# A change to a kernel

A Trainium2 kernel in raw Bass. Each change is traced through the code before it is run; then its result is given, and at the end why.

## The inputs

From the reference program:

~~~python
kernel_name = 'mk_adj_ffn_d2_adj_r2_a0d0bd'
~~~

The reference program's inputs, by name, type and shape:

~~~text
x: float32 [5000, 128]
adj: float32 [5000, 5000]
L0_gnn_h0: float32 [5000, 128]
L0_gnn_y: float32 [5000, 16]
L0_ffn_Wr: float32 [128, 8]
L0_ffn_W1s: float32 [128, 512]
L0_ffn_b1s: float32 [512]
L0_ffn_W2s: float32 [512, 128]
L0_ffn_b2s: float32 [128]
L0_ffn_W1p: float32 [8, 128, 512]
L0_ffn_b1p: float32 [8, 512]
L0_ffn_W2p: float32 [8, 512, 128]
L0_ffn_b2p: float32 [8, 128]
L1_gnn_weight: float32 [257, 128]
L1_gnn_bias: float32 [128]
L1_ffn_gate_w: float32 [128, 8]
L1_ffn_gate_b: float32 [8]
L1_ffn_W1: float32 [8, 128, 256]
L1_ffn_b1: float32 [8, 256]
L1_ffn_W2: float32 [8, 256, 128]
L1_ffn_b2: float32 [8, 128]
~~~

## The kernel

This version passes the check below. Parts that the changes do not touch are left out, as marked.

~~~python
from contextlib import ExitStack
import numpy as np
import concourse.bass as bass
from concourse import mybir
ALU = mybir.AluOpType
ACT = mybir.ActivationFunctionType
F32 = mybir.dt.float32
F32R = mybir.dt.float32r
BF16 = mybir.dt.bfloat16
U32 = mybir.dt.uint32
AX = mybir.AxisListType
N = 5000
P = 128
D = 128
CW = 512
CH = -(-N // CW)
NB = CH * CW // P
TB = CW // P
CLS = 16
E = 8
ALPHA = 0.1
L1_EPS = 1e-12
# ... lines 23 to 31 stand in the diff
ADJ_BUFS = 5
H_BUFS = 3
ABS_BUFS = 8
GROUPS = P // 32
HID = (4, 2)
TILE = CW
REGION = CH * CW
TILES = (2 * CH * CW + E * (TILE - 1)) // TILE
SLOTS = E * REGION + TILE
LAST_ROW = E * REGION
ROW = D + 2
IDC, WTC = D, D + 1
XT_BUFS, WB_BUFS, YO_BUFS, YIN_BUFS = 4, 3, 2, 4
# ... lines 45 to 50 stand in the diff
Z_AT = {"bias": 1, "edge": 2, "aux": 3, "turn_aux": 7, "copy_aux": 9, "product": 10, "aggregate": 1, "residual": 11,
        "stats": 12, "var": 13, "power": 14, "norm": 16, "turn": 18, "copy": 19, "router": 20, "logits": 21,
        "top": (23, 25, 27), "exp": (23, 25, 27, 29), "weights": 33, "rank": 29, "place": 31, "scatter": 36}
def plain(k, b):
    return isinstance(k, int) and k == 0 or b % 4 == 3
# ... lines 56 to 62 left out
def kernel_body(nc, x_t, adj_in, adj_out, h0_t, y_t, wr0, w1s, b1_0, w2s, b2_0,
# ... lines 64 to 66 left out
    def sb(name, shape, dt=F32):
        t = ctx.enter_context(nc.sbuf_tensor(name, shape, dt))
        place[name] = nc.sbuf_base - int(np.prod(shape[1:])) * mybir.dt.size(dt)
        return t
    def over(name, shape, dt, old, offset=0):
        return nc.alloc_sbuf_tensor_at(name, shape, dt, offset=place[old] + offset)
    def psum(name):
        return ctx.enter_context(nc.psum_tensor(name, [P, CW], F32))
    def sem(name):
        return ctx.enter_context(nc.semaphore(name))
# ... lines 77 to 79 left out
    stage = sb("stage", [P, CH * CW])
    ymov = sb("ymov", [P, 2, CW], F32R)
    ring = sb("ring", [P, 5, LB * CW])
# ... lines 83 to 94 left out
    xnfh = sb("xnfh", [P, CW], F32R)
    xnfl = sb("xnfl", [P, CW], F32R)
# ... lines 97 to 104 stand in the diff
    wlow = over("wlow", [P, 4 * CW], F32R, "xt")
    xnh = ysta[:].rearrange("p (b d) -> p b d", b=NB)
# ... lines 107 to 112 left out
    y_last = ring[:].rearrange("p l n -> p (l n)").rearrange("p (j c n) -> p j c n", j=CH, c=2)
# ... lines 114 to 119 left out
    ones = sb("ones", [P, P])
    groups = sb("groups", [P, 1])
    ones_row = ones[0:1, :]
# ... lines 123 to 132 left out
    mv = sb("mv", [P, NB, 2])
    vareps = sb("vareps", [P, NB])
# ... lines 135 to 142 stand in the diff
    ex = sb("ex", [P, TB, E])
    lg2 = sb("lg2", [P, TB, E])
# ... lines 145 to 179 left out
    abank = psum("agg")
    ubank = [psum("u0"), psum("u1")]
    dbank = [psum("d0"), psum("d1")]
    misc = psum("misc")
    rows_dram = nc.dram_tensor("rows_scratch", [SLOTS, ROW], F32, kind="Internal").ap()
# ... lines 185 to 192 left out
    up_high, up_split = sem("up_high"), sem("up_split")
    b2_turned, b2_copied, b2_written = sem("b2_turned"), sem("b2_copied"), sem("b2_written")
    high_written, low_written, rest_written = sem("high_written"), sem("low_written"), sem("rest_written")
    small_landed = sem("small_landed")
    yraw_landed = [sem(f"yraw_landed{i}") for i in range(3)]
# ... lines 198 to 210 stand in the diff
    rowsum_made, rl_chain = sem("rowsum_made"), sem("rl_chain")
    ffn_up, ffn_gelu, ffn_down, ffn_added = sem("ffn_up"), sem("ffn_gelu"), sem("ffn_down"), sem("ffn_added")
# ... lines 213 to 216 left out
    rows_nulled = [sem(f"rows_nulled{i}") for i in range(3)]
# ... lines 218 to 235 left out
    def wait(eng, s, value):
        if isinstance(value, int) and value <= 0:
            return
        eng.wait_ge(s, value)
    def carry(eng, s):
        eng.sem_inc(s, 1)
    def cols(chunk):
        return bass.ds(chunk * CW, CW)
# ... lines 244 to 253 stand in the diff
        for k in range(3):
            iteration(k, True, k >= 1)
        with eng.Fori(3, CH) as k:
            iteration(k, True, True)
        iteration(CH, False, True)
    def split_low(eng, low, raw, high):
        return eng.tensor_tensor(low, raw, high.bitcast(F32), ALU.subtract)
# ... lines 261 to 274 stand in the diff
    def up_weights(i):
        if i == 0:
            return ffn[:], ws1h[:], ws1l[:]
        n = i - 1 if i <= E else i - 1 - E
        at, low = slice(n * CW, (n + 1) * CW), slice(n % 4 * CW, (n % 4 + 1) * CW)
        return stage[:, at], whigh[:, at], wlow[:, low]
    def tile_layer(t):
        return 0 if t < TILES else 1
    def tile_part(t, what, hb=0):
        hid = HID[tile_layer(t)]
        at, n = {"high": (hb * D, D), "low": ((hid + hb) * D, D), "down": ((2 * hid + hb) * D, D),
                 "bias2": (3 * hid * D, D), "bias1": ((3 * hid + 1) * D + hb, 1)}[what]
        part = wb[:, t % WB_BUFS, at:at + n]
        return part if what in ("high", "low") else part.bitcast(F32)
    def tile_count(i, last):
        return len(range(i, last, YO_BUFS))
    def load_back(eng, dst, layer, j, landed):
        eng.dma_start(dst, y_dram[layer].rearrange("(c p b) d -> p c (b d)", c=2, p=P)[:, :, j * TB * D:(j + 1) * TB * D]
                      ).then_inc(landed, 16)
    block = ctx.enter_context(nc.Block())
    @block.sync
# ... lines 296 to 323 stand in the diff
                             ).then_inc(ymov_landed, 16)
        def load_y(first, last, landed):
            n = (last - first) * YP
            dst = hflat[:, 0:YP] if first == 0 else stage[:, (first - 1) * YP:(last - 1) * YP]
            for g in range(4):
# ... lines 329 to 344 stand in the diff
        sp.dma_start(wr[:, 0, :], wr0).then_inc(small_landed, 16)
# ... lines 346 to 357 stand in the diff
                    sp.dma_start(stage[:, 0:E * CW].rearrange("p (e f) -> p e f", e=E), w1p.rearrange("e d f -> d e f")
# ... lines 359 to 375 stand in the diff
            wait(sp, ids_made, t - XT_BUFS + 1)
            wait(sp, yo_made, t - XT_BUFS + 1)
            sp.dma_start(xt[:, t % XT_BUFS, :, :],
                         rows_dram[bass.ds(row, TILE), :].rearrange("(p q) d -> p q d", q=TB)
# ... lines 380 to 382 left out
            sp.dma_start(wb[:, t % WB_BUFS, 0:BLOB[layer]].bitcast(F32),
                         blob_dram[layer][bass.ds(e, 1)].rearrange("o p f -> (o p) f")
                         ).then_inc(wb_landed[t % WB_BUFS], 16)
        def z_load(k, l):
# ... lines 387 to 394 stand in the diff
        sp.wait_ge(abs_made, CH * NB)
        sp.dma_start(wgs, wg[0:2 * D, :].rearrange("(g d) o -> d g o", g=2)).then_inc(graph_weights_landed, 16)
# ... lines 397 to 411 left out
        for l in range(5, LOADS):
            z_load(0, l)
        with sp.Fori(1, CH) as k:
            for l in range(LOADS):
# ... lines 416 to 430 left out
    def _(pe):
        def transposes(src, done):
            for t in range(TB):
                last = pe.transpose(misc[:, t * P:(t + 1) * P], src(t), ident[:])
            last.then_inc(done, 1)
        def shared_up(j, hb):
# ... lines 437 to 439 left out
            at, u = slice(hb * P, (hb + 1) * P), ubank[0]
# ... lines 441 to 455 left out
        def router(S, j, which):
            wait(pe, S["xnf_made"], j + 1)
            for t in range(TB):
                last = pe.matmul(misc[:, t * E:(t + 1) * E], xnf[:, t * P:(t + 1) * P], wr[:, which, :],
# ... lines 460 to 464 left out
        def count_ranks(g):
            wait(pe, oh_made, g + 1)
            flat = oh[:].rearrange("p t e -> p (t e)")
            pe.matmul(misc[:, 0:TB * E], upper[:], flat, start=True, stop=False, skip_group_check=True)
            for d in range(1, TB):
                pe.matmul(misc[:, d * E:TB * E], every[:], flat[:, 0:(TB - d) * E], start=False, stop=False,
                          skip_group_check=True)
            for t in range(TB):
                last = pe.matmul(misc[:, TB * E:(TB + 1) * E], every[:], oh[:, t, :], start=False, stop=t == TB - 1,
                                 skip_group_check=True)
            last.then_inc(rank_made, 1)
        def turn_b2():
            pe.wait_ge(consts_set, 1)
            pe.wait_ge(small_landed, 16 * 7)
            pe.transpose(ubank[0][0:1 + E, 0:P], b2[:], ident[:])
            pe.transpose(ubank[0][0:E, P:2 * P], b2z[:], ident[:]).then_inc(b2_turned, 1)
        def a_iteration(k, agg, mid, run_ffn):
            S = SA
            for s in range(STEPS):
                if agg and s < NB:
                    if s == 0:
                        wait(pe, ymov_landed, 64 * (k + 1))
                    if isinstance(k, int) and k == 0 and s % Y_BLOCKS == 0:
                        pe.wait_ge(y_split, s // Y_BLOCKS + 1)
                    wait(pe, m_made, k * NB + s - 1)
                    pe.matmul(sbank[s % 2][:], ysta[:, s * P:(s + 1) * P], ymov[:, k % 2, :],
                              start=True, stop=True).then_inc(s_made, 1)
                if run_ffn:
                    if isinstance(k, int) and k == 2 and s == 0:
                        pe.wait_ge(up_split, 1)
                        pe.wait_ge(weights_landed, 16)
                        pe.wait_ge(b2_copied, 1)
                    if s in A_AT["up"]:
                        shared_up(k - 2, A_AT["up"].index(s))
                if agg and LAG <= s < NB + LAG:
# ... lines 500 to 502 left out
                    if isinstance(k, int) and k == 0 and b % 2 == 0:
                        pe.wait_ge(xn_ready, b // 2 + 1)
                    wait(pe, m_made, k * NB + b + 1)
                    pe.matmul(abank[:], xn[:, b, :], m[:, b % M_BUFS, :], start=b == 0, stop=b == NB - 1
                              ).then_inc(S["agg_blocks"], 1)
                if run_ffn and s in A_AT["down"]:
                    shared_down(k - 2, A_AT["down"].index(s))
# ... lines 510 to 516 stand in the diff
                    wait(pe, posn_read, j)
                    for t in range(TB):
# ... lines 519 to 527 stand in the diff
                    turn_norm(S, k - 1)
                if mid and s == A_AT["router"]:
# ... lines 530 to 532 left out
        def add_abs(k, g):
            wait(pe, abs_made, k * NB + (g + 1) * GROUPS)
            if g == 0:
                wait(pe, abs_copied, k)
            for i in range(GROUPS):
# ... lines 538 to 543 stand in the diff
            wait(pe, tile_low, t)
            for q in range(TB):
                last = pe.transpose(sbank[0][:, q * P:(q + 1) * P], xt[:, t % XT_BUFS, q, 0:D], ident[:])
            last.then_inc(tile_turned, 1)
        def tile_up_part(t, hb):
            n = hidden_before(t) + hb
            u = ubank[n % 2]
            if hb == 0:
# ... lines 552 to 557 stand in the diff
        def tile_down_part(t, hb):
            n, hid = hidden_before(t) + hb, HID[tile_layer(t)]
# ... lines 560 to 584 left out
        def z_iteration(k, agg, mid):
            S = SZ
            for s in range(STEPS):
                if agg and LAG <= s < NB + LAG:
# ... lines 589 to 591 left out
                    if isinstance(k, int) and k == 0 and b % TB == 0:
                        pe.wait_ge(back_made, b // TB + 1)
                    if isinstance(k, int) and k == 1 and b == 0:
                        pe.wait_ge(back_low, CH)
                        pe.wait_ge(back_high, CH)
                    if plain(k, b):
                        l = b // LB
                        wait(pe, ring2_landed[l % 5], 16 * (k * (LOADS // 5) + l // 5 + 1))
                        pe.matmul(abank[:], xn[:, b, :], ring[:, l % 5, b % LB * CW:(b % LB + 1) * CW],
# ... lines 601 to 613 left out
                if mid and s == Z_AT["product"]:
# ... lines 615 to 617 left out
                    if isinstance(k, int) and k == 1:
                        pe.wait_ge(graph_weights_landed, 48)
                    for t in range(TB):
                        pe.matmul(misc[:, t * P:(t + 1) * P], auxf[:, t * P:(t + 1) * P], wgs[:, 0, :],
                                  start=True, stop=False)
                        last = pe.matmul(misc[:, t * P:(t + 1) * P], aggf[:, t * P:(t + 1) * P], wgs[:, 1, :],
                                         start=False, stop=True)
                    last.then_inc(S["agg_turned"], 1)
                if mid and s == Z_AT["turn"]:
# ... lines 627 to 634 left out
    def _(act):
        def y_high_copy(c):
            act.wait_ge(yraw_landed[min(c, 2)], 16 * 4)
            raw, at = y_piece(c)
# ... lines 639 to 656 stand in the diff
        def store_high(layer):
            f = HID[layer] * D
# ... lines 659 to 661 left out
        def store_low(layer, half):
            f = HID[layer] * D
            experts = slice(4 * half, 4 * half + 4) if layer == 0 else slice(0, E)
            act.wait_ge(up_split, (5 + 4 * half, 1 + E + 4)[layer])
# ... lines 666 to 678 left out
        def copy_b2():
            act.wait_ge(b2_turned, 1)
            act.copy(b2rows[:, 0, :], ubank[0][0:1 + E, 0:P])
            act.copy(b2rows[0:E, 1, :], ubank[0][0:E, P:2 * P]).then_inc(b2_copied, 1)
# ... lines 683 to 685 left out
        def copy_norm(S, j, g):
            wait(act, S["xnc_turned"], j + 1)
            wait(act, S["router_made"], j)
            if S is SA:
                wait(act, xnf_split, j)
            act.copy(xnf[:], misc[:]).then_inc(S["xnf_made"], 1)
            act.copy(xrow[:, :, 1, 0:D], xrow[:, :, 0, 0:D]).then_inc(row_doubled, 1)
        def a_iteration(k, agg, mid, run_ffn):
            j = k - 1
            for s in range(STEPS):
                if isinstance(k, int) and k == 0:
                    if s % Y_BLOCKS == 0 and s // Y_BLOCKS + 1 < Y_PIECES:
                        y_high_copy(s // Y_BLOCKS + 1)
                if isinstance(k, int) and k == 1:
# ... lines 700 to 715 left out
                if isinstance(k, int) and k == 2:
                    if s == 2:
                        act.wait_ge(up_split, 1 + E)
                        act.dma_start(stage[:, 0:E * HID[1] * D].rearrange("p (e f) -> p e f", e=E),
# ... lines 720 to 723 left out
                    if 14 <= s < 18:
                        up_high_copy(1 + E + s - 14)
# ... lines 726 to 732 stand in the diff
                    wait(act, SA["agg_turned"], j)
                    act.copy(aggf[:], abank[:]).then_inc(SA["aggf_made"], 1)
                if mid and s == 1:
# ... lines 736 to 741 stand in the diff
                    wait(act, ffn_down, i * HID[0] + (1 if hb >= H_BUFS else 0))
                    act.activation(h[:, hb % H_BUFS, :], ubank[0][:], ACT.Gelu, bias=b1[:, hb:hb + 1]
                                   ).then_inc(ffn_gelu, 1)
                if agg and 1 <= s <= NB:
                    b = s - 1
                    wait(act, m_made, k * NB + b + 1)
                    if b % GROUPS == 0:
                        wait(act, abs_added, k * (NB // GROUPS) + b // GROUPS + 1 - ABS_BUFS // GROUPS)
                    act.activation(mabs[:, b % ABS_BUFS, :], m[:, b % M_BUFS, :], ACT.Abs).then_inc(abs_made, 1)
                if mid and s == A_AT["copy"]:
                    copy_norm(SA, j, j)
                if mid and s == A_AT["high"]:
# ... lines 754 to 756 left out
                    act.copy(xnfh[:], xnf[:]).then_inc(xnf_high, 1)
# ... lines 758 to 760 left out
        def tile_high_part(t):
            act.wait_ge(tile_turned, t + 1)
            wait(act, tile_up, hidden_before(t))
            act.copy(xnfh[:], sbank[0][:]).then_inc(tile_high, 1)
        def run_tiles(first, last):
            tile_high_part(first)
            for t in range(first, last):
                for hb in range(HID[tile_layer(t)]):
# ... lines 769 to 771 left out
                    act.activation(h[:, n % H_BUFS, :], ubank[n % 2][:], ACT.Gelu, bias=tile_part(t, "bias1", hb)
# ... lines 773 to 777 left out
        def z_iteration(k, agg, mid):
            j = k - 1
            for s in range(STEPS):
                if isinstance(k, int) and k == 0 and s % TB == 2 and s // TB < CH:
                    c = s // TB
                    act.wait_ge(back_made, c + 1)
                    act.copy(xnh[:, c * TB:(c + 1) * TB, :], xn[:, c * TB:(c + 1) * TB, :]).then_inc(back_high, 1)
                if isinstance(k, int) and k == 1 and s == 0:
                    act.wait_ge(SA["mid_chain"], 4 * CH)
                if agg and s < NB and not plain(k, s):
                    l, i = s // LB, split_at(s)
                    if s % LB == 0:
                        wait(act, ring2_landed[l % 5], 16 * (k * (LOADS // 5) + l // 5 + 1))
                    if i >= ADJ_BUFS:
                        wait(act, SZ["agg_blocks"], k * NB + split_block(i - ADJ_BUFS) + 1)
                    elif not (isinstance(k, int) and k == 1):
                        wait(act, SZ["agg_blocks"], (k - 1) * NB + split_block(i - ADJ_BUFS + SPLITS) + 1)
                    act.copy(adj_part(0, s), ring[:, l % 5, (s % LB) * CW:(s % LB + 1) * CW]
                             ).then_inc(adj_high, 1)
                if mid and s == Z_AT["aggregate"]:
                    wait(act, SZ["agg_blocks"], k * NB)
                    wait(act, SZ["agg_turned"], j)
                    act.copy(aggf[:], abank[:]).then_inc(SZ["aggf_made"], 1)
                if mid and s == Z_AT["aux"]:
                    wait(act, aux_turned, j)
                    act.copy(aux[:], xn[:, blks(j), :]).then_inc(aux_made, 1)
                if mid and s == Z_AT["copy_aux"]:
                    wait(act, aux_turned, j + 1)
                    wait(act, SZ["agg_turned"], j)
                    act.copy(auxf, misc[:]).then_inc(auxf_made, 1)
# ... lines 808 to 821 left out
    def _(dve):
# ... lines 823 to 827 left out
        def norm_var(at, chain, done, var_ready):
            dve.wait_ge(chain, done + 1)
# ... lines 830 to 833 left out
            dve.wait_ge(chain, done + 2)
            dve.tensor_scalar(vareps[:, at:at + TB], mv[:, at:at + TB, 1], LN_EPS, None, ALU.add
                              ).then_inc(var_ready, 1)
        def norm_apply(at, src, dst, rstd_ready, count, done):
            dve.wait_ge(rstd_ready, count)
# ... lines 839 to 841 left out
            last.then_inc(done, 1)
# ... lines 843 to 846 left out
        def router_logits(S, j, biased):
            wait(dve, S["router_made"], j + 1)
            wait(dve, weights_made, CH + j if S is SZ else j)
            v = misc[:, 0:TB * E].rearrange("p (t e) -> p t e", t=TB)
            if biased:
                dve.tensor_tensor(lg[:], v, gateb[:], ALU.add).then_inc(S["router_chain"], 1)
# ... lines 853 to 855 left out
            dve.tensor_reduce(red2[:], lg[:], AX.X, ALU.max).then_inc(S["router_chain"], 1)
# ... lines 857 to 859 left out
        def top_two(S, j, g, part):
            count = [(0, 4, 6)[part]]
            def step(ins):
                count[0] += 1
                ins.then_inc(S["top_chain"], 1)
                dve.wait_ge(S["top_chain"], TOP_STEPS * j + count[0])
# ... lines 866 to 873 left out
            elif part == 1:
                wait(dve, ex2_made, j if S is SA else CH)
                dve.tensor_reduce(top2[:], lg2[:], AX.X, ALU.max).then_inc(top2_made, 1)
# ... lines 877 to 885 left out
        def row_weights(S, j, g):
            steps = 2 if S is SA else 4
            count = [0]
            def step(ins):
                count[0] += 1
                ins.then_inc(S["weight_chain"], 1)
                dve.wait_ge(S["weight_chain"], steps * j + count[0])
            for c in range(2):
                dve.tensor_copy(xrow[:, :, c, IDC], tokid[:, c, blks(j)])
            if S is SA:
# ... lines 896 to 899 left out
                dve.tensor_tensor(xrow[:, :, 1, WTC], ex2[:], red2[:], ALU.mult).then_inc(weights_made, 1)
            else:
# ... lines 902 to 908 left out
                dve.tensor_tensor(xrow[:, :, 1, WTC], ex2[:], red2[:], ALU.mult).then_inc(weights_made, 1)
        def place_rows(g):
# ... lines 911 to 916 left out
            dve.tensor_tensor(base[:], misc[:, TB * E:(TB + 1) * E], base[:], ALU.add).then_inc(posn_read, 1)
# ... lines 918 to 935 left out
        def make_table(layer):
# ... lines 937 to 954 left out
            dve.tensor_reduce(tile_e[:], passed, AX.X, ALU.add)
            step(dve.tensor_tensor(shifted, passed, over_tiles(shift[:, 0, :]), ALU.mult))
            step(dve.tensor_reduce(tile_row[:], shifted, AX.X, ALU.add))
            step(dve.scalar_tensor_tensor(tile_row[:], tiles[:], float(TILE), tile_row[:], ALU.mult, ALU.add))
            dve.tensor_scalar(table[:, layer, 0, :], tile_row[:], float(LAST_ROW), None, ALU.min)
            dve.tensor_scalar(table[:, layer, 1, :], tile_e[:], float(E - 1), None, ALU.min).then_inc(table_made, 1)
            step(dve.tensor_tensor(passed, passed, over_tiles(shift[:, 1, :]), ALU.mult))
            step(dve.tensor_reduce(tile_end[:], passed, AX.X, ALU.add))
            step(dve.tensor_tensor(tile_end[:], tile_end[:], tile_row[:], ALU.subtract))
            step(dve.tensor_scalar(tile_end[:], tile_end[:], base[:, 0:1], None, ALU.add))
            step(dve.tensor_tensor(drop[:], inner[:].unsqueeze(1).to_broadcast([P, TILES, TB]),
                                   tile_end[:].unsqueeze(2).to_broadcast([P, TILES, TB]), ALU.is_ge))
            step(dve.tensor_scalar(drop[:], drop[:], NO_ROW, None, ALU.mult))
# ... lines 968 to 971 left out
        def tile_out(t):
            buf, layer = t % YO_BUFS, tile_layer(t)
            yb = (ffn, term)[t % 2]
            dve.wait_ge(tile_down, hidden_before(t + 1))
            wait(dve, yo_made, t - 1)
            dve.tensor_tensor(yb[:].rearrange("p (q d) -> p q d", q=TB), dbank[t % 2][:].rearrange("p (q d) -> p q d", q=TB),
                              tile_part(t, "bias2").unsqueeze(1).to_broadcast([P, TB, D]), ALU.add).then_inc(yb_made, 1)
            wait(dve, y_scattered[buf], 16 * TB * (t // YO_BUFS))
            dve.tensor_tensor(ids[:, buf, :], xt[:, t % XT_BUFS, :, IDC], drop[:, t % TILES, :], ALU.add
                              ).then_inc(ids_made, 1)
            dve.wait_ge(yb_made, t + 1)
            dve.tensor_tensor(yo[:, buf, :, :], yb[:].rearrange("p (q d) -> p q d", q=TB),
                              xt[:, t % XT_BUFS, :, WTC:WTC + 1].to_broadcast([P, TB, D]), ALU.mult).then_inc(yo_made, 1)
# ... lines 985 to 990 left out
        def input_stats(i, part):
            if part == 0:
                dve.wait_ge(x_landed[i], 16)
            for b in (i * 10 + 2 * part, i * 10 + 2 * part + 1):
                last = dve.bn_stats(stats0[:, b, :], xres[:, b, :])
            if part == 4:
                last.then_inc(setup_chain, 1)
        def input_var(i):
            piece = slice(i * 10, i * 10 + 10)
# ... lines 1000 to 1004 left out
            dve.tensor_scalar(vareps[:, piece], mv[:, piece, 1], LN_EPS, None, ALU.add).then_inc(setup_chain, 1)
        def input_norm(i, part):
            dve.wait_ge(setup_rstd, i + 1)
            for b in (i * 10 + 2 * part, i * 10 + 2 * part + 1):
                last = dve.tensor_scalar(xn[:, b, :], xres[:, b, :], mv[:, b, 0:1], rstd[:, b:b + 1],
                                         ALU.subtract, ALU.mult)
# ... lines 1011 to 1015 left out
        def up_low(i):
            raw, high, low = up_weights(i)
            dve.wait_ge(up_high, i + 1)
            if i > 4:
# ... lines 1020 to 1025 stand in the diff
        input_var(0)
        def a_iteration(k, agg, mid, run_ffn):
            S, at = SA, A_AT
            for s in range(STEPS):
                if isinstance(k, int) and k == 0:
# ... lines 1031 to 1038 left out
                if isinstance(k, int) and k == 1 and 24 <= s <= 24 + E:
# ... lines 1040 to 1044 left out
                if isinstance(k, int) and k == 2 and 18 <= s < 22:
                    if s == 18:
                        dve.wait_ge(upz_landed, 16)
                    up_low(1 + E + s - 18)
# ... lines 1049 to 1096 stand in the diff
                    dve.scalar_tensor_tensor(xres[:, blks(j), :], aux[:], ALPHA, xres[:, blks(j), :], ALU.mult, ALU.add
                                             ).then_inc(S["mid_chain"], 1)
# ... lines 1099 to 1101 left out
                    for t in range(TB):
                        row = rows_of(j)(t)
                        last = dve.scalar_tensor_tensor(row, misc[:, t * P:(t + 1) * P], rinv[:, t:t + 1], row,
                                                        ALU.mult, ALU.add)
# ... lines 1106 to 1116 left out
                if run_ffn and s == at["add"]:
# ... lines 1118 to 1120 left out
                    dve.tensor_tensor(xres[:, blks(i), :], xres[:, blks(i), :],
                                      dbank[0][:].rearrange("p (t d) -> p t d", t=TB), ALU.add).then_inc(ffn_added, 1)
# ... lines 1123 to 1131 left out
        def back_add(c):
# ... lines 1133 to 1135 left out
            for i in range(2):
                if i:
                    dve.wait_ge(back_chain, 4 * c + 1)
                dve.tensor_tensor(xs, xs, y_back[:, c % YIN_BUFS, i, :].rearrange("p (t d) -> p t d", t=TB), ALU.add
# ... lines 1140 to 1149 left out
        def z_iteration(k, agg, mid):
            S, at = SZ, Z_AT
            for s in range(STEPS):
                if isinstance(k, int) and k == 0:
# ... lines 1154 to 1163 left out
                if agg and s < NB and not plain(k, s):
                    l = s // LB
                    if s % LB == 0:
                        wait(dve, ring2_landed[l % 5], 16 * (k * (LOADS // 5) + l // 5 + 1))
# ... lines 1168 to 1177 left out
                if mid and s == at["edge"]:
                    j = k - 1
                    wait(dve, S["mid_chain"], 5 * j + 1)
                    for t in range(TB):
                        row = rows_of(j)(t)
                        last = dve.scalar_tensor_tensor(row, wedge, redge[:, bass.ds(j * TB + t, 1)], row,
# ... lines 1184 to 1216 left out
    def _(pool):
# ... lines 1218 to 1226 left out
        def input_power(i):
            pool.wait_ge(setup_chain, 3 * i + 3)
            piece = slice(i * 10, i * 10 + 10)
            pool.tensor_tensor(rstd[:, piece], vareps[:, piece], mhalf[:, piece], ALU.pow).then_inc(setup_rstd, 1)
# ... lines 1231 to 1243 left out
        def power(at, var_ready, done, count):
            wait(pool, var_ready, count)
            pool.tensor_tensor(rstd[:, at:at + TB], vareps[:, at:at + TB], mhalf[:, 0:TB], ALU.pow).then_inc(done, 1)
        def scatter_rows(layer, g, i):
            t, c = divmod(i, 2)
            if i == 0:
# ... lines 1250 to 1252 left out
                if layer == 0 and isinstance(g, int) and g < 2:
                    pool.wait_ge(rows_nulled[g], 16 * (1 + E if g == 0 else E))
                elif layer == 0:
                    wait(pool, rows_nulled[2], 16 * E * (g - 1))
# ... lines 1257 to 1260 left out
        def scatter_tile(t):
            layer, buf = tile_layer(t), t % YO_BUFS
            pool.wait_ge(yo_made, t + 1)
            for q in range(TB):
                pool.indirect_dma_start(
                    out=y_dram[layer], out_offset=bass.IndirectOffsetOnAxis(ap=ids[:, buf, q:q + 1], axis=0),
                    in_=yo[:, buf, q, :], in_offset=None, bounds_check=2 * P * NB - 1, oob_is_err=False
                    ).then_inc(y_scattered[buf], 16)
# ... lines 1269 to 1308 left out
def kernel(**inputs):
# ... lines 1310 to 1318 left out
    def columns(v):
# ... lines 1320 to 1350 left out
    for name, v in arrays.items():
        feed[f"in_{name}"] = np.ascontiguousarray(v)
        args.append(nc.dram_tensor(f"in_{name}", v.shape, _mybir.dt.from_np(v.dtype), kind="ExternalInput").ap())
    args.append(nc.dram_tensor("out_x", [P, NB, D], _mybir.dt.float32, kind="ExternalOutput").ap())
# ... lines 1355 to 1358 left out
~~~

## The check

Each version is built for the chip and then run in the instruction-level simulator with its race detector on. The run must end, and the outputs must be finite and agree with the reference within bounds. A version can fail by a data race, a semaphore race, a deadlock, NaN or inf, wrong values, a read of memory that it has not written, or a refusal by the build. The simulator fills memory that was never written with NaN and refuses most reads of bytes that still belong to an earlier tile.

## Change 1, to the kernel above

~~~diff
--- before.py
+++ after.py
@@ -23,9 +23,6 @@
 LN_EPS = 1e-5
 LB = 4
 LOADS = NB // LB
-DEFER = 2
-XPER = DEFER * NB // (CH - DEFER)
-XB = XPER // DEFER
 LAG = 2
 STEPS = NB + LAG + 1
 M_BUFS = 4
@@ -45,6 +42,34 @@
 NO_ROW = 1e9
 FAR = 1e30
 BLOB = tuple(4 * D * hid - D * hid + D + hid for hid in HID)
+def pairs_of(k):
+    if k < 2:
+        return list(range(k + 1))
+    n = CH - 2
+    half = [n // 2] if k - 2 < n // 2 else []
+    return sorted([0, 1, k] + [(k - 2 + d) % n + 2 for d in list(range(1, n // 2)) + half])
+PAIRS = [pairs_of(k) for k in range(CH)]
+def load_order():
+    loads, held, number = [], {}, {}
+    for k in range(CH):
+        for i in range(LOADS):
+            for out in (False, True):
+                l = i
+                if out and k == 0:
+                    l = i - 2
+                if out and l not in PAIRS[k]:
+                    continue
+                if out:
+                    turn, slots = sum(1 for ld in loads if ld[2] and (ld[0] > 2) == (k > 2)), (2, 3, 5, 6) if k > 2 else (2, 3)
+                else:
+                    turn, slots = (l, (0, 1, 4, 3)) if k == 0 else ((k - 1) * LOADS + l, (0, 1, 4))
+                slot = slots[turn % len(slots)]
+                number[slot] = number.get(slot, 0) + 1
+                loads.append((k, l, out, slot, number[slot], held.get(slot)))
+                held[slot] = (k, l, out)
+    return loads
+LOAD_ORDER = load_order()
+LOAD_AT = {(k, l, out): (slot, 16 * n) for k, l, out, slot, n, _ in LOAD_ORDER}
 A_AT = {"aggregate": 0, "residual": 9, "stats": 10, "var": 11, "power": 12, "norm": 13, "turn": 16, "copy": 17,
         "router": 19, "logits": 20, "top": (21, 22, 23), "weights": 26, "rank": 25, "place": 27, "scatter": 29,
         "high": 38, "low": 40, "up": (2, 11, 20, 29), "down": (4, 13, 22, 31), "add": 33}
@@ -97,8 +122,7 @@
     ffn = sb("ffn", [P, CW])
     term = sb("term", [P, CW])
     aux = sb("aux", [P, TB, D])
-    junk = sb("junk", [P, 2, CW], BF16)
-    late = ring[:, 4, :].rearrange("p (b g n) -> p b g n", b=2, g=2)
+    edge_cols = ffn
     xnl = over("xnl", [P, CH * CW], F32R, "stage")
     hflat = h[:].rearrange("p b n -> p (b n)")
     whigh = over("whigh", [P, E * CW], F32R, "wb")
@@ -135,8 +159,8 @@
     rstd = sb("rstd", [P, NB])
     mhalf = sb("mhalf", [P, NB])
     redge = sb("redge", [P, NB])
-    rpart = sb("rpart", [P, NB])
-    xpart = sb("xpart", [P, XPER])
+    rpart = sb("rpart", [P, CH, NB])
+    esum = sb("esum", [P, NB])
     rl = sb("rl", [P, TB])
     rinv = sb("rinv", [P, TB])
     lg = sb("lg", [P, TB, E])
@@ -198,13 +222,12 @@
     y_high, y_split = sem("y_high"), sem("y_split")
     ymov_landed = sem("ymov_landed")
     dve_carried, pool_carried, sp_carried = sem("dve_carried"), sem("pool_carried"), sem("sp_carried")
-    act_carried = sem("act_carried")
     setup_chain, setup_rstd = sem("setup_chain"), sem("setup_rstd")
     xn_ready = sem("xn_ready")
-    ring_landed = [sem(f"ring_landed{i}") for i in range(4)]
+    ring_landed = [sem(f"ring_landed{i}") for i in range(7)]
     ring2_landed = [sem(f"ring2_landed{i}") for i in range(5)]
-    late_landed = [sem(f"late_landed{i}") for i in range(2)]
-    late_read, edges_read, redge_chain = sem("late_read"), sem("edges_read"), sem("redge_chain")
+    edges_read, redge_chain = sem("edges_read"), sem("redge_chain")
+    cols_added, cols_copied, cols_turned, cols_made = sem("cols_added"), sem("cols_copied"), sem("cols_turned"), sem("cols_made")
     abs_copied = sem("abs_copied")
     graph_weights_landed, h0_landed = sem("graph_weights_landed"), sem("h0_landed")
     s_made, m_made, abs_made, abs_added = sem("s_made"), sem("m_made"), sem("abs_made"), sem("abs_added")
@@ -244,10 +267,8 @@
     def blks(chunk):
         return bass.ds(chunk * TB, TB)
     def a_pipeline(eng, iteration):
-        for k in range(3):
+        for k in range(CH):
             iteration(k, True, k >= 1, k >= 2)
-        with eng.Fori(3, CH) as k:
-            iteration(k, True, True, True)
         iteration(CH, False, True, True)
         iteration(CH + 1, False, False, True)
     def z_pipeline(eng, iteration):
@@ -261,14 +282,14 @@
     YP = 2 * CW
     Y_PIECES = CH * CW // YP
     Y_BLOCKS = YP // P
-    def only_in(k):
-        return isinstance(k, int) and k < DEFER
-    def in_slot(k, l):
-        return (k * LOADS + l) % 4 if only_in(k) else l % 2
-    def in_count(k, l):
-        if only_in(k):
-            return 16 * ((k * LOADS + l) // 4 + 1)
-        return 16 * (DEFER * LOADS // 4 + (k - DEFER) * (LOADS // 2) + l // 2 + 1)
+    def slot_part(slot, b):
+        if slot < 5:
+            return ring[:, slot, b * CW:(b + 1) * CW]
+        return stage[:, ((slot - 5) * LB + b) * CW:((slot - 5) * LB + b + 1) * CW]
+    def edges_done(k, l):
+        return LB * (sum(len(PAIRS[c]) for c in range(k)) + PAIRS[k].index(l) + 1)
+    def cols_done(k, l):
+        return sum(c != i for c in range(k + 1) for i in PAIRS[c] if c < k or i <= l)
     def y_piece(c):
         raw = hflat[:, 0:YP] if c == 0 else stage[:, (c - 1) * YP:c * YP]
         return raw, slice(c * YP, (c + 1) * YP)
@@ -296,28 +317,28 @@
     def _(sp):
         def load_x(i):
             sp.dma_start(xres[:, i * 10:(i + 1) * 10, :], x_t[:, i * 10:(i + 1) * 10, :]).then_inc(x_landed[i], 16)
-        def load_in(k, l):
-            sp.dma_start(ring[:, in_slot(k, l), :], adj_in[k, :, l * LB * CW:(l + 1) * LB * CW]
-                         ).then_inc(ring_landed[in_slot(k, l)], 16)
-        def both_loads(k, l):
-            wait(sp, edges_read, (k - DEFER) * NB + (l - 1) * LB)
-            load_in(k, l)
-            if isinstance(k, int) and l < 2:
-                sp.wait_ge(m_made, (k * LOADS + l - 1) * LB)
-            sp.dma_start(ring[:, 2 + l % 2, :], adj_out[k, :, l * LB * CW:(l + 1) * LB * CW]
-                         ).then_inc(ring_landed[2 + l % 2], 16)
-        def late_loads(k, i):
-            b = (k - DEFER) * XB + i % XB
-            wait(sp, late_read, (k - DEFER) * XPER + i - 1)
-            carry(sp, sp_carried)
-            for g, adj in enumerate((adj_in, adj_out)):
-                sp.dma_start(late[:, i % 2, g, :], adj[i // XB, :, bass.ds(b * CW, CW)]
-                             ).then_inc(late_landed[i % 2], 16)
+        def load_adj(k, l, out, slot, old):
+            if old is not None:
+                k0, l0, out0 = old
+                if out0 and l0 != k0:
+                    sp.wait_ge(cols_added, cols_done(k0, l0))
+                elif out0 or l0 in PAIRS[k0]:
+                    sp.wait_ge(edges_read, edges_done(k0, l0))
+                if not out0:
+                    sp.wait_ge(m_made, k0 * NB + (l0 + 1) * LB)
+            elif slot >= 5:
+                sp.wait_ge(up_split, 1 + E + 4)
+            adj, dst = (adj_out if out else adj_in), (ring[:, slot, :] if slot < 5 else
+                                                      stage[:, (slot - 5) * LB * CW:(slot - 4) * LB * CW])
+            sp.dma_start(dst, adj[k, :, l * LB * CW:(l + 1) * LB * CW]).then_inc(ring_landed[slot], 16)
+        def load_next(count):
+            for k, l, out, slot, n, old in LOAD_ORDER[load_next_at[0]:load_next_at[0] + count]:
+                load_adj(k, l, out, slot, old)
+            load_next_at[0] += count
+        load_next_at = [0]
         def load_ymov(k, buf):
             wait(sp, s_made, (k - 1) * NB)
-            carry(sp, sp_carried)
             wait(sp, ymov_landed, 64 * k)
-            carry(sp, sp_carried)
             for dst, src in enumerate((0, 2, 1, 3)):
                 sp.dma_start(ymov[32 * dst:32 * dst + 32, buf, :].bitcast(F32),
                              ysta[32 * src:32 * src + 32, cols(k)].bitcast(F32)
@@ -329,16 +350,15 @@
                 sp.dma_start(dst[32 * g:32 * g + 32, :], y_t[:, first * YP:first * YP + n]).then_inc(landed, 16)
         load_y(0, 1, yraw_landed[0])
         load_x(0)
-        load_in(0, 0)
+        load_next(1)
         load_y(1, 2, yraw_landed[1])
         sp.wait_ge(y_split, 1)
         load_ymov(0, 0)
         load_x(1)
-        load_in(0, 1)
-        load_in(0, 2)
+        load_next(3)
         load_y(2, Y_PIECES, yraw_landed[2])
         load_x(2)
-        load_in(0, 3)
+        load_next(1)
         load_x(3)
         for dst, src in ((b1, b1_0), (b2, b2_0), (b1z, b1_1), (b2z, b2_1)):
             sp.dma_start(dst[:], src).then_inc(small_landed, 16)
@@ -346,12 +366,11 @@
         sp.dma_start(wr[:, 1, :], gate_w).then_inc(small_landed, 16)
         sp.dma_start(gateb[:], gate_b.to_broadcast([P, TB * E]).rearrange("p (t e) -> p t e", t=TB)
                      ).then_inc(small_landed, 16)
-        for k in range(DEFER):
-            if k == 1:
-                load_ymov(1, 1)
+        for k in range(CH):
+            if k:
+                load_ymov(k, k % 2)
             for l in range(0 if k else 4, LOADS):
-                wait(sp, m_made, (k * LOADS + l - 3) * LB)
-                load_in(k, l)
+                load_next(2 if k and l in PAIRS[k] else 1)
                 if k == 1 and l == 2:
                     sp.wait_ge(y_split, Y_PIECES)
                     sp.dma_start(ffn[:], w1s).then_inc(up_landed, 16)
@@ -359,17 +378,6 @@
                                  ).then_inc(up_landed, 16)
             if k == 1:
                 sp.dma_start(ws2[:], w2s.rearrange("(k p) d -> p k d", p=P)).then_inc(weights_landed, 16)
-        def loads_of(k, buf):
-            load_ymov(k, buf)
-            for l in range(LOADS):
-                if isinstance(k, int) and l < 2:
-                    sp.wait_ge(m_made, (k * LOADS + l - 3) * LB)
-                both_loads(k, l)
-                for i in range(l * XPER // LOADS, (l + 1) * XPER // LOADS):
-                    late_loads(k, i)
-        loads_of(DEFER, DEFER % 2)
-        with sp.Fori(DEFER + 1, CH) as k:
-            loads_of(k, sp.snap(k % 2))
         def load_tile(t):
             layer = tile_layer(t)
             row = sp.value_load(table[0:1, layer, 0, t % TILES:t % TILES + 1], min_val=0, max_val=LAST_ROW)
@@ -387,8 +395,9 @@
             wait(sp, SZ["agg_blocks"], k * NB + (l - 4) * LB)
             sp.dma_start(ring[:, l % 5, :], adj_in[k, :, l * LB * CW:(l + 1) * LB * CW]
                          ).then_inc(ring2_landed[l % 5], 16)
-        sp.wait_ge(edges_read, (CH - DEFER) * NB)
-        sp.wait_ge(late_read, DEFER * NB)
+        sp.wait_ge(edges_read, edges_done(CH - 1, CH - 1))
+        sp.wait_ge(cols_added, cols_done(CH - 1, CH - 1))
+        sp.wait_ge(m_made, CH * NB)
         for l in range(5):
             sp.dma_start(ring[:, l, :], adj_in[0, :, l * LB * CW:(l + 1) * LB * CW]).then_inc(ring2_landed[l], 16)
         sp.wait_ge(SA["agg_blocks"], CH * NB)
@@ -510,7 +519,10 @@
                 if isinstance(k, int) and k == 1 and s == 0:
                     turn_b2()
                 if agg and s >= 6 and s % GROUPS == 2:
-                    add_abs(k, s // GROUPS - 1)
+                    l = s // GROUPS - 1
+                    add_abs(k, l)
+                    if l in PAIRS[k] and l != k:
+                        add_cols(k, l)
                 if mid and s == 3:
                     j = k - 1
                     wait(pe, abs_copied, k)
@@ -519,9 +531,16 @@
                         last = pe.matmul(misc[:, t:t + 1], absum[:, t * P:(t + 1) * P], groups[:],
                                          start=True, stop=True)
                     last.then_inc(rowsum_made, 1)
+                    if j:
+                        pe.wait_ge(cols_copied, j)
+                        for t in range(TB):
+                            last = pe.matmul(misc[:, TB + t:TB + t + 1], edge_cols[:, t * P:(t + 1) * P], groups[:],
+                                             start=True, stop=True)
+                        last.then_inc(cols_turned, 1)
                 if mid and s == 7:
                     j = k - 1
                     wait(pe, rl_chain, 3 * j + 1)
+                    wait(pe, cols_made, j)
                     wait(pe, S["aggf_made"], j + 1)
                     transposes(lambda t: aggf[:, t * P:(t + 1) * P], S["agg_turned"])
                 if mid and s == A_AT["turn"]:
@@ -538,6 +557,16 @@
                 last = pe.matmul(dbank[1][32 * i:32 * i + 32, :], ones[:, 0:32], mabs[:, (g * GROUPS + i) % ABS_BUFS, :],
                                  start=g == 0, stop=g == NB // GROUPS - 1)
             last.then_inc(abs_added, 1)
+        def add_cols(k, l):
+            slot, _ = LOAD_AT[k, l, True]
+            pe.wait_ge(edges_read, edges_done(k, l))
+            if k > 1:
+                wait(pe, cols_copied, k - 1)
+            columns = [i for i in PAIRS[k] if i != k]
+            for i in range(GROUPS):
+                last = pe.matmul(ubank[1][32 * i:32 * i + 32, :], ones[:, 0:32], slot_part(slot, i),
+                                 start=l == columns[0], stop=l == columns[-1])
+            last.then_inc(cols_added, 1)
         a_pipeline(pe, a_iteration)
         def turn_in(t):
             pe.wait_ge(xt_landed[t % XT_BUFS], 16 * (t // XT_BUFS + 1))
@@ -552,6 +581,8 @@
                 pe.wait_ge(tile_low, t + 1)
                 pe.wait_ge(wb_landed[t % WB_BUFS], 16 * (t // WB_BUFS + 1))
             wait(pe, tile_gelu, n - 1)
+            if n == 1:
+                pe.wait_ge(cols_copied, CH - 1)
             pe.matmul(u[:], tile_part(t, "high", hb), xnfh[:], start=True, stop=False)
             pe.matmul(u[:], tile_part(t, "high", hb), xnfl[:], start=False, stop=False)
             pe.matmul(u[:], tile_part(t, "low", hb), xnfh[:], start=False, stop=True).then_inc(tile_up, 1)
@@ -639,18 +670,13 @@
             act.copy(ysta[:, at], raw).then_inc(y_high, 1)
         def null_rows(k, e):
             nulls = yo[:].rearrange("p y t d -> p (y t d)")[:, 0:TB * ROW]
-            done = rows_nulled[min(k, 2) if isinstance(k, int) else 2]
+            done = rows_nulled[min(k, 2)]
             if e == 0:
                 act.wait_ge(nulls_set, 1)
-                if not isinstance(k, int):
-                    wait(act, done, 16 * E * (k - 2))
-                    carry(act, act_carried)
-            if isinstance(k, int):
-                at = LAST_ROW if e == E else e * REGION + k * TILE
-                to = rows_dram[at:at + TILE, :]
-            else:
-                to = rows_dram[bass.ds(k * TILE + e * REGION, TILE), :]
-            act.dma_start(to.rearrange("(p q) d -> p (q d)", p=P), nulls).then_inc(done, 16)
+                if k > 2:
+                    act.wait_ge(done, 16 * E * (k - 2))
+            at = LAST_ROW if e == E else e * REGION + k * TILE
+            act.dma_start(rows_dram[at:at + TILE, :].rearrange("(p q) d -> p (q d)", p=P), nulls).then_inc(done, 16)
         def up_high_copy(i):
             raw, high, low = up_weights(i)
             act.copy(high, raw).then_inc(up_high, 1)
@@ -726,7 +752,7 @@
                     if s == 24:
                         store_high(1)
                         store_low(1, 0)
-                if agg and s >= 6 and s % 4 == 2 and (s - 6) // 4 <= (E if isinstance(k, int) and k == 0 else E - 1):
+                if agg and s >= 6 and s % 4 == 2 and (s - 6) // 4 <= (E - 1 if k else E):
                     null_rows(k, (s - 6) // 4)
                 if mid and s == A_AT["aggregate"]:
                     wait(act, SA["agg_blocks"], k * NB)
@@ -736,6 +762,11 @@
                     wait(act, abs_added, k * (NB // GROUPS))
                     wait(act, rowsum_made, j)
                     act.copy(absum[:], dbank[1][:]).then_inc(abs_copied, 1)
+                    if j:
+                        act.wait_ge(cols_added, cols_done(j, CH))
+                        act.wait_ge(up_split, 1)
+                        wait(act, cols_turned, j - 1)
+                        act.copy(edge_cols[:], ubank[1][:]).then_inc(cols_copied, 1)
                 if run_ffn and s in A_AT["up"]:
                     i, hb = k - 2, A_AT["up"].index(s)
                     wait(act, ffn_up, i * HID[0] + hb + 1)
@@ -1020,6 +1051,8 @@
                 dve.wait_ge(low_written, 16 if i <= E else 32)
             split_low(dve, low, raw, high).then_inc(up_split, 1)
         dve.memset(redge[:], 0.0).then_inc(redge_chain, 1)
+        dve.memset(rpart[:], 0.0).then_inc(redge_chain, 1)
+        dve.wait_ge(redge_chain, 2)
         y_low(0)
         for part in range(5):
             input_stats(0, part)
@@ -1049,48 +1082,38 @@
                 if agg and s < NB:
                     l = s // LB
                     if s % LB == 0:
-                        wait(dve, ring_landed[in_slot(k, l)], in_count(k, l))
+                        dve.wait_ge(ring_landed[LOAD_AT[k, l, False][0]], LOAD_AT[k, l, False][1])
                     wait(dve, s_made, k * NB + s + 1)
                     wait(dve, S["agg_blocks"], k * NB + s + 1 - M_BUFS)
                     wait(dve, abs_made, k * NB + s + 1 - M_BUFS)
                     dve.tensor_tensor(m[:, s % M_BUFS, :], sbank[s % 2][:],
-                                      ring[:, in_slot(k, l), (s % LB) * CW:(s % LB + 1) * CW], ALU.mult).then_inc(m_made, 1)
-                edges = agg and not (isinstance(k, int) and k < DEFER)
-                if edges and s % LB == 2 and s < NB:
-                    i = s // LB
-                    wait(dve, late_landed[i % 2], 32 * ((k - DEFER) * (XPER // 2) + i // 2 + 1))
-                    if i == 0:
-                        wait(dve, redge_chain, 3 * (k - DEFER) + 1)
-                    dve.tensor_tensor_reduce(late[:, i % 2, 0, :], late[:, i % 2, 0, :], late[:, i % 2, 1, :],
-                                             1.0, 0.0, ALU.mult, ALU.add, xpart[:, i:i + 1]).then_inc(late_read, 1)
-                if edges and 1 <= s <= NB:
-                    b = s - 1
+                                      slot_part(LOAD_AT[k, l, False][0], s % LB), ALU.mult).then_inc(m_made, 1)
+                b = s - 1 if k else s - 8
+                if agg and 0 <= b < NB and b // LB in PAIRS[k]:
                     l = b // LB
-                    piece = slice((b % LB) * CW, (b % LB + 1) * CW)
+                    (into, _), (outgoing, count) = LOAD_AT[k, l, False], LOAD_AT[k, l, True]
                     if b % LB == 0:
-                        wait(dve, ring_landed[2 + l % 2], in_count(k, l))
-                    if b == 0:
-                        wait(dve, redge_chain, 3 * (k - DEFER) + 1)
-                    wait(dve, edges_read, (k - DEFER) * NB + b - 1)
-                    dve.tensor_tensor_reduce(junk[:, b % 2, :], ring[:, l % 2, piece], ring[:, 2 + l % 2, piece],
-                                             1.0, 0.0, ALU.mult, ALU.add, rpart[:, b:b + 1]).then_inc(edges_read, 1)
-                if edges and s == NB + 1:
-                    wait(dve, edges_read, (k - DEFER + 1) * NB)
-                    wait(dve, redge_chain, 3 * (k - DEFER) + 1)
-                    dve.tensor_tensor(redge[:], redge[:], rpart[:], ALU.add).then_inc(redge_chain, 1)
-                    wait(dve, late_read, (k - DEFER + 1) * XPER)
-                    some = redge[:, bass.ds((k - DEFER) * XB, XB)]
-                    for c in range(DEFER):
-                        wait(dve, redge_chain, 3 * (k - DEFER) + 2 + c)
-                        dve.tensor_tensor(some, some, xpart[:, c * XB:(c + 1) * XB], ALU.add).then_inc(redge_chain, 1)
+                        dve.wait_ge(ring_landed[outgoing], count)
+                    part = slot_part(outgoing, b % LB)
+                    dve.tensor_tensor_reduce(part, slot_part(into, b % LB), part, 1.0, 0.0, ALU.mult, ALU.add,
+                                             rpart[:, k, b:b + 1]).then_inc(edges_read, 1)
+                if k == CH and s == 14:
+                    dve.wait_ge(edges_read, edges_done(CH - 1, CH - 1))
+                    dve.tensor_reduce(esum[:], rpart[:].rearrange("p k b -> p b k"), AX.X, ALU.add).then_inc(redge_chain, 1)
+                    dve.wait_ge(redge_chain, 3)
+                    dve.wait_ge(cols_made, CH - 1)
+                    dve.tensor_tensor(redge[:], redge[:], esum[:], ALU.add).then_inc(redge_chain, 1)
                 if mid and s == 4:
                     j = k - 1
                     wait(dve, rowsum_made, j + 1)
+                    wait(dve, cols_turned, j)
                     dve.tensor_scalar(rl[:], misc[:, 0:TB], L1_EPS, None, ALU.max).then_inc(rl_chain, 1)
                     wait(dve, rl_chain, 3 * j + 1)
                     dve.reciprocal(rinv[:], rl[:]).then_inc(rl_chain, 1)
                     wait(dve, rl_chain, 3 * j + 2)
                     dve.tensor_scalar(rinv[:], rinv[:], 1.0 - ALPHA, None, ALU.mult).then_inc(rl_chain, 1)
+                    if j:
+                        dve.tensor_copy(redge[:, j * TB:(j + 1) * TB], misc[:, TB:2 * TB]).then_inc(cols_made, 1)
                 if mid and s == at["residual"]:
                     j = k - 1
                     wait(dve, h0_landed, 16 * (j + 1))
~~~

### Trace

**Step 1, the diff in order.**
- Constants: DEFER, XPER and XB go. `PAIRS`, `LOAD_ORDER` and `LOAD_AT` arrive.
- SBUF: junk, late and xpart go. `edge_cols = ffn`; rpart becomes [P,10,40]; esum is new.
- Semaphores: ring_landed 4 to 7, four `cols_*` added, late_* and act_carried removed.
- `a_pipeline`: fully unrolled, k = 0..11.
- Helpers: `slot_part` puts slots 5 and 6 in stage; `edges_done` and `cols_done` count.
- SP: one static load list, then new drain waits before the z loads.
- PE: `add_cols` into ubank[1], column turn into misc[:,4:8], new waits at s == 7 and at tile n == 1.
- ACT: null_rows with plain integers, ubank[1] copied to edge_cols.
- DVE: rpart memset, in-place products, final reduction, redge column copy.

**Step 2, do the pairs cover everything?** CH = 10, NB = 40, LB = 4. PAIRS[0] = [0], PAIRS[1] = [0,1], PAIRS[2] = [0..6], PAIRS[5] = [0,1,5,6,7,8,9], PAIRS[6] = [0,1,6,7,8,9], PAIRS[9] = [0,1,2,3,4,9]. Lengths are 1,2,7,7,7,7,6,6,6,6 = 55, which is 10 diagonal plus 45 unordered pairs. Row sums go to rpart[:,k,b]; column sums go to chunk k. This equals the old sum if in*out is symmetric, as adjacency and transpose give. The construction of the arrays is left out.

**Step 3, does `load_next` stay aligned?** k = 0 list: in0 s0, in1 s1, in2 s4, out0 s2, in3 s3, in4 s0 and so on, 11 entries. Calls 1+3+1 plus six of 1 give 11. For k >= 1 each l has one entry, or two when l is in PAIRS[k], matching `2 if k and l in PAIRS[k] else 1`.

**Step 4, slot reuse.**
- in(0,4) takes slot 0 from in(0,0): edges_read 4 and m_made 4. DVE reads that slot for edges at s = 8..11 (`s - 8`), needing in2 and out0, both issued. m at s = 16 then gets in4. No cycle.
- out(1,0) takes slot 3 from in(0,7): m_made 32. out(1,1) takes slot 2 from out(0,0): edges_read 4.
- out(2,0) takes slot 3 from out(1,0): cols_added 1, made by PE at k = 1, s = 6. out(2,1) takes slot 2 from out(1,1): edges_read 12.
- out(3,0) takes slot 2 from out(2,5): cols_done(2,5) = 1 + 5 = 6.

Every wait matches the last reader. `cols_added` follows `edges_read` through PE's own wait, so DVE's in-place write is covered too.

**Step 5, can SP and PE lock?** For k = 2, out(2,l) waits for the tile two earlier. That is at PE s = 4(l-2)+6 = 4l-2, which needs m blocks only through load l-1, already issued. DVE edges of l-2 end at s = 4l-4. For k > 2 there are four out slots, so more slack. in(l) waits for in(l-3), whose out tile is earlier in the SP order. The chain advances.

**Step 6, landing counts.** Could ring_landed be met by two DMAs at once? Load n+1 of a slot is issued only after m_made, edges_read or cols_added, each after DVE passed `dve.wait_ge(ring_landed...)` for n. The Trainium skill's page on DMA warns of two DMAs in flight sharing a semaphore; here only one is in flight per slot.

**Step 7, stage slots 5 and 6.** They cover columns 0:2048 and 2048:4096 of 5120. First use is out(3,3), the third out tile of k = 3, behind `up_split` 13. The last up_low is i = 12 at DVE k = 2, s = 21, the 13th increment; it also follows up_high. Later xnl shares these bytes, but DVE has by then passed `wait(dve, cols_turned, j)` with j = 9, which follows all 45 cols_added. Other overlays on stage are left out.

**Step 8, ubank[1].** Shared up uses ubank[0] and add_abs uses dbank[1]. Four matmuls write quadrants 32i; each has start at columns[0] and stop at columns[-1]. The Trainium skill's PSUM page makes `first_mm` clearing per bank and quadrant, so the four chains do not disturb one another. Operands are fp32 in SBUF, legal for PE. ACT copies after cols_done(j,CH); PE for the next k waits cols_copied k-1. Iteration k = 1 has no earlier contents. Tiles first use this bank at n = 1, behind cols_copied 9.

**Step 9, ffn as edge_cols.** w1s lands there during k = 1. The first copy is at ACT k = 2, s = 1, behind up_split 1, given by DVE at k = 1, s = 24 after up_high. Rewrites wait cols_turned j-1: j = 2 needs 1. tile_out writes ffn after DVE's cols_turned 9. Printed lines show no other user in this phase.

**Step 10, misc.** PE at s = 3 writes 0:4, then 4:8 of one bank. Does DVE read while PE still writes? `wait(dve, cols_turned, j)` closes that: j = 0 needs none, j = 9 needs 9. The transposes at s = 7 wait rl_chain and cols_made j. Each single matmul is a closed group, so clearing bits harms no sum.

**Step 11, DVE sums.** redge_chain goes 1, 2 (waited), 3 by reduce (waited), 4 by add. edges_done(9,9) = 4*(49+6) = 220, the full total. cols_made 9 comes from k = 2..10. Chunk 0 keeps zero from the memset. Every unpaired rpart cell is zero, not unwritten. Does an unprinted z line wait for 25 on redge_chain? The printed edge step waits only mid_chain, and those lines are left out. In-place part is both in1 and out at equal addresses, as `late` was for in0.

**Step 12, null_rows and ymov.** k = 3 waits rows_nulled[2] >= 128, exactly k = 2's eight DMAs. Pool's 16*8*(g-1) is 128 at g = 2. k = 0 alone takes e = 8. load_ymov(k) waits s_made (k-1)*40, so PE is done with the same buffer's k-2 contents, and ymov_landed 64*k.

**Step 13, drain and space.** z ring loads wait 220, cols_done(9,9) = 45 and m_made 400, covering DVE and PE readers. SBUF per partition: -2048 - 40 + 1440 + 160 = -488 bytes. Semaphores rise by 3; the total is left out.

**Step 14, forecast.** No fault emerged. The riskiest new access is SP overwriting an out slot that PE still streams, closed by `sp.wait_ge(cols_added, cols_done(k0, l0))`. Next is edge_cols over ffn, closed by `act.wait_ge(up_split, 1)`. Residual risk lies in unseen stage or ffn users. The version is expected to pass.

Verdict before the run: it passes the check (chance of passing: 80 in 100).

### Result

The version passed the check. It also gave the right result on a Trainium2 chip.

## Why change 1 passed

A near version failed with a data race:

~~~text
PsumBankConflict: PSUM bank conflict (core 0): DVE READ(misc) and the earlier PE WRITE(misc) both use PSUM bank 7, partitions 0-31, and nothing orders them: the earlier instruction is PE instruction #1897 and engine DVE is only synchronized with PE instructions through #1893.
Prior Instruction I-5424 :  PE Matmult out=[dt.float32@misc_set+7:[[512, 128], [1, 1]]] in=[dt.float32@groups_set:[[1, 128], [1, 1]], dt.float32@ffn_set+384:[[512, 128], [1, 128]]] start_tensor_calc=True stop_tensor_calc=True tile_size=(128, 128) tile_position=(0, 0)  update:S[cols_turned]++1
[cut]
~~~

From that version to this one:

~~~diff
--- before.py
+++ after.py
@@ -1107,4 +1107,5 @@
                     j = k - 1
                     wait(dve, rowsum_made, j + 1)
+                    wait(dve, cols_turned, j)
                     dve.tensor_scalar(rl[:], misc[:, 0:TB], L1_EPS, None, ALU.max).then_inc(rl_chain, 1)
                     wait(dve, rl_chain, 3 * j + 1)
@@ -1113,5 +1114,4 @@
                     dve.tensor_scalar(rinv[:], rinv[:], 1.0 - ALPHA, None, ALU.mult).then_inc(rl_chain, 1)
                     if j:
-                        dve.wait_ge(cols_turned, j)
                         dve.tensor_copy(redge[:, j * TB:(j + 1) * TB], misc[:, TB:2 * TB]).then_inc(cols_made, 1)
                 if mid and s == at["residual"]:
~~~

The weakest place is PSUM bank `misc` at `mid and s == 3`. PE first writes row sums to columns 0:4 and increments `rowsum_made`. For j of 1 or more it then writes four column sums to columns 4:8 and increments `cols_turned`. DVE's `tensor_scalar(rl[:], misc[:, 0:TB], ...)` reads other columns of the same bank, so `rowsum_made` alone lets it overlap the second four matmuls. `wait(dve, cols_turned, j)` before that read keeps them apart.

The near version had this wait only before the `tensor_copy` of `misc[:, TB:2 * TB]`. Its message names PE #1897, writing `misc_set+7` from `ffn_set+384`. That is the t = 3 matmul of the new group, the one carrying `cols_turned`. DVE was synchronized only through #1893, four instructions earlier, which is the end of the row-sum group. The cut message does not print the DVE instruction, but only the `tensor_scalar` read of `misc` lies between the two waits.

The deciding rule stands in the message and in the Trainium skill's PSUM page: accesses by two engines must be ordered by bank and quadrant, and disjoint columns still collide. That page measured such collisions as hardware errors. This version ran right on the chip; the near one has no chip run shown.

The trace in hindsight. Step 10 decided it: it asked whether DVE reads `misc` while PE still writes the same bank, and closed that with `wait(dve, cols_turned, j)`, the very wait the near version had too late. Recounted and right: 55 pairs, 11 entries for k = 0, 220 edges, 45 column tiles, -488 bytes, 3 more semaphores.

Step 14 ranked the slot overwrite and the `ffn` reuse as riskiest and left the bank wait unranked. Steps 2, 7, 9, 11 and 13 rested partly on left-out lines: how the adjacency arrays are built, other users of stage and `ffn`, z waits on `redge_chain`, and the semaphore total. The pass settles these for this version and its inputs.

To carry over. When a change adds a second PE write group to a PSUM bank and quadrant that another engine already reads, check that each read of that bank and the added group are ordered, the read waiting for the group or the group waiting for the read, even where the columns are disjoint.
